# A change to a kernel

A Trainium2 kernel in Tile for eight cores. Each change is traced through the code before it is run; then its result is given, and at the end why.

## The inputs

From the reference program:

~~~python
kernel_name = 'mk_prb_d1_jaxref_r8_367c42'
_drawn_inputs = setup_float32
def setup_float32(seed: int=0):
    np.random.seed(seed)
    _w = jnp.asarray
    def _L0_attn_setup():
        import jax, jax.numpy as jnp
        import numpy as np
        EMBED_DIM = 128
        NUM_HEADS = 16
        D_K = EMBED_DIM // NUM_HEADS
        B, T = (4, 256)
        key = jax.random.key(0)
        k_x, k_wqkv, k_wo = jax.random.split(key, 3)
        x = jax.random.normal(k_x, (B, T, EMBED_DIM), dtype=jnp.float32)
        std = np.sqrt(2.0 / EMBED_DIM).astype(np.float32)
        W_qkv = jax.random.normal(k_wqkv, (EMBED_DIM, 3 * EMBED_DIM), dtype=jnp.float32) * std
        b_qkv = jnp.zeros((3 * EMBED_DIM,), dtype=jnp.float32)
        W_o = jax.random.normal(k_wo, (EMBED_DIM, EMBED_DIM), dtype=jnp.float32) * std
        b_o = jnp.zeros((EMBED_DIM,), dtype=jnp.float32)
        return {'x': x, 'W_qkv': W_qkv, 'b_qkv': b_qkv, 'W_o': W_o, 'b_o': b_o}
    _L0_attn_in = _L0_attn_setup()
    def _L0_ffn_setup():
        import jax, jax.numpy as jnp
        import numpy as np
        B, S, D, F, E, K = (2, 256, 128, 256, 8, 2)
        key = jax.random.key(0)
        ks = jax.random.split(key, 5)
        scale = 0.02
        return {'x': jax.random.normal(ks[0], (B, S, D), dtype=jnp.float32), 'Wg': jax.random.normal(ks[1], (E, D), dtype=jnp.float32) * scale, 'W1': jax.random.normal(ks[2], (E, F, D), dtype=jnp.float32) * scale, 'W2': jax.random.normal(ks[3], (E, F, D), dtype=jnp.float32) * scale, 'W3': jax.random.normal(ks[4], (E, D, F), dtype=jnp.float32) * scale}
    _L0_ffn_in = _L0_ffn_setup()
    _d = {'L0_attn_x': _L0_attn_in['x'], 'L0_attn_W_qkv': _L0_attn_in['W_qkv'], 'L0_attn_b_qkv': _L0_attn_in['b_qkv'], 'L0_attn_W_o': _L0_attn_in['W_o'], 'L0_attn_b_o': _L0_attn_in['b_o'], 'L0_ffn_Wg': _L0_ffn_in['Wg'], 'L0_ffn_W1': _L0_ffn_in['W1'], 'L0_ffn_W2': _L0_ffn_in['W2'], 'L0_ffn_W3': _L0_ffn_in['W3']}
    _x0 = _d['L0_attn_x']
    _d['L0_attn_x'] = jax.random.normal(jax.random.fold_in(jax.random.key(0), 1), (4, 512, 128), dtype=_x0.dtype)
    del _x0
    return _d
def setup_float32(seed=0):
    import zlib
    import numpy as np
    out = dict(_drawn_inputs(seed))
    spreads = {'L0_attn_b_qkv': (0.0, 0.1), 'L0_attn_b_o': (0.0, 0.345)}
    factors = {'L0_ffn_Wg': 8.0, 'L0_ffn_W1': 8.0, 'L0_ffn_W2': 8.0, 'L0_ffn_W3': 8.0}
    for name, (base, spread) in spreads.items():
        noise = np.random.default_rng([zlib.crc32(name.encode()), seed]).standard_normal(out[name].shape)
        drawn = base * np.exp(spread * noise) if base else spread * noise
        out[name] = jnp.asarray(drawn.astype(out[name].dtype))
    for name, factor in factors.items():
        out[name] = (out[name] * factor).astype(out[name].dtype)
    return out
def setup_inputs():
    return {k: jnp.asarray(v).astype(jnp.bfloat16) for k, v in setup_float32(0).items()}
~~~

## The kernel

This version passes the check below.

~~~python
import ml_dtypes
import numpy as np
import concourse.bass as bass
from concourse import mybir
from concourse.kernels.custom_comms.operand import get_peer_info
from concourse.libnrt import ArmIdentity, TRN2_NUM_CORES_PER_NODE
BF = mybir.dt.bfloat16
F32 = mybir.dt.float32
I32 = mybir.dt.int32
ACT = mybir.ActivationFunctionType
ALU = mybir.AluOpType
AX = mybir.AxisListType
ENG = mybir.EngineType
T, D, H, DK, E, F = 512, 128, 16, 8, 8, 256
NEG = -1.0e30
SCALE = float(DK) ** -0.5
SUM_LO, SUM_HI = 1.0e-18, 1.0e18
N_ARMS = 4 * TRN2_NUM_CORES_PER_NODE
def input_shard_spec():
    return {
        "L0_attn_x": (("core_a", "core_b"), None, None),
    }
def _chip(arm):
    first = int(arm) // 8 * 8
    cores = [ArmIdentity(k, n=N_ARMS) for k in range(first, first + 8)]
    return [c.pa for c in sorted(cores, key=lambda c: c.logical % 8)]
def _engines(src, dst):
    return get_peer_info(src, dst).peer_dma_mask.bit_count()
def _constants():
    iota = np.tile(np.arange(8, dtype=np.float32), (128, 1))
    hmx = np.zeros((128, 8, 64), np.float32)
    hmx[np.arange(128), (np.arange(128) // DK) % 8, :] = 1.0
    k = np.arange(128)[:, None, None]
    p = np.arange(2)[None, :, None]
    i = np.arange(64)[None, None, :]
    keep = (k <= 2 * i + p).astype(np.float32).reshape(128, 128)
    q = np.arange(128)[:, None, None]
    k = np.arange(256)[None, None, :]
    tri = np.where(k > 2 * q + p, NEG, 0.0).astype(np.float32)
    cb = np.concatenate([keep, iota], axis=1)
    return cb, hmx, tri
def kernel(tc, ins, outs):
    nc = tc.nc
    x = ins["L0_attn_x"]
    wqkv, bqkv = ins["L0_attn_W_qkv"], ins["L0_attn_b_qkv"]
    wo, bo = ins["L0_attn_W_o"], ins["L0_attn_b_o"]
    wg, w1, w2, w3 = ins["L0_ffn_Wg"], ins["L0_ffn_W1"], ins["L0_ffn_W2"], ins["L0_ffn_W3"]
    out = outs[0]
    cb_np, hmx_np, tri_np = _constants()
    cb_d = nc.inline_tensor(cb_np.astype(ml_dtypes.bfloat16), name="const_cb")
    hmx_d = nc.inline_tensor(hmx_np.astype(ml_dtypes.bfloat16), name="const_hm")
    tri_d = nc.inline_tensor(tri_np.astype(ml_dtypes.bfloat16), name="const_tri")
    with (
        tc.sbuf_pool(name="sb", bufs=1) as sb,
        tc.psum_pool(name="ps", bufs=2) as ps,
        tc.psum_pool(name="ms", bufs=3) as ms,
        tc.psum_pool(name="ps1", bufs=1) as ps1,
        nc.allow_low_precision(reason="bf16 operands"),
    ):
        order = tc.manual_schedule(engines={ENG.PE, ENG.DVE, ENG.Activation, ENG.Pool})
        order.__enter__()
        x_sb = sb.tile([128, 4, D], BF, name="x_sb")
        wqkv_sb = sb.tile([128, 384], BF, name="wqkv_sb")
        hmx = sb.tile([128, 8, 64], BF, name="hmx")
        cbt = sb.tile([128, 136], BF, name="cbt")
        xq = sb.tile([128, 2, 2, D], BF, name="xq")
        w1T = sb.tile([128, 1, E * F], BF, name="w1T")
        w2T = sb.tile([128, 1, E * F], BF, name="w2T")
        w3T = sb.tile([128, 2, E * D], BF, name="w3T")
        wo_sb = sb.tile([128, D], BF, name="wo_sb")
        bo_sb = sb.tile([1, D], BF, name="bo_sb")
        tri = sb.tile([128, 2, 256], BF, name="tri")
        nc.sync.dma_start(out=x_sb[:, 0:2], in_=x[0, 0:256].rearrange("(j p) d -> p j d", p=128))
        nc.scalar.preload_act_table_set("natural_log_exp_and_others")
        nc.scalar.dma_start(out=wqkv_sb[:], in_=wqkv[:, :])
        nc.sync.dma_start(out=x_sb[:, 2:4], in_=x[0, 256:512].rearrange("(j p) d -> p j d", p=128))
        nc.sync.dma_start(out=hmx[:], in_=hmx_d[:, :, :])
        nc.sync.dma_start(out=cbt[:], in_=cb_d[:, :])
        nc.sync.dma_start_transpose(out=w1T[:], in_=w1.rearrange("e f d -> (e f) d"))
        nc.sync.dma_start_transpose(out=w2T[:], in_=w2.rearrange("e f d -> (e f) d"))
        nc.sync.dma_start_transpose(out=w3T[:], in_=w3.rearrange("e d f -> (e d) f"))
        nc.sync.dma_start(out=tri[:], in_=tri_d[:, :, :])
        iota = cbt[:, 128:136]
        keep2 = cbt[:, 0:128].rearrange("k (p i) -> k p i", p=2)
        ident = sb.tile([128, 128], BF, name="ident")
        center = sb.tile([128, 128], BF, name="center")
        nc.vector.memset(ident[:], 0.0)
        nc.gpsimd.affine_select(
            out=ident[:], in_=ident[:], compare_op=ALU.not_equal, fill=1.0, base=0, pattern=[[-1, 128]],
            channel_multiplier=1,
        )
        zero = sb.tile([128, 512], BF, name="zero")
        nc.vector.memset(zero[:], 0.0)
        eps = sb.tile([128, 1], F32, name="eps")
        nc.vector.memset(eps[:], 1e-5)
        ones = sb.tile([128, 128], BF, name="ones")
        nc.vector.memset(ones[:], 1.0)
        pid = nc.vector.partition_id()
        par = nc.vector.snap(pid % 2, min_val=0, max_val=1)
        bqv = sb.tile([128, 2], BF, name="bqv")
        nc.gpsimd.dma_start(out=bqv[:], in_=bqkv.rearrange("(s p) -> p s", s=3)[:, 0::2])
        wg_sb = sb.tile([8, D], BF, name="wg_sb")
        nc.gpsimd.dma_start(out=wg_sb[:], in_=wg[:, :])
        nc.gpsimd.dma_start(
            out=xq[:].rearrange("q a c d -> q a (c d)"), in_=x[0].rearrange("(a q c) d -> q a (c d)", a=2, c=2)
        )
        nc.gpsimd.dma_start(out=wo_sb[:], in_=wo[:, :])
        nc.gpsimd.dma_start(out=bo_sb[:], in_=bo[:].rearrange("(o d) -> o d", o=1))
        P = sb.tile([128, 4, H, 4, 64], BF, name="P")
        vaug = sb.tile([128, 4, H, DK + 1], BF, name="vaug")
        recv = sb.tile([128, 4, 2, 2, D], BF, name="recv")
        bq = sb.tile([128, 1], F32, name="bq")
        bv = sb.tile([128, 128], BF, name="bv")
        KT = sb.tile([128, 512], BF, name="KT")
        selv = sb.tile([128, 64], BF, name="selv")
        nc.vector.tensor_copy(
            selv[:].unsqueeze(2), ident[:].rearrange("p (i c) -> p i c", c=2)[:, :, bass.ds(par, 1)]
        )
        nc.vector.tensor_scalar(center[:], ident[:], -1.0 / D, None, op0=ALU.add)
        nc.gpsimd.memset(vaug[:, :, :, DK : DK + 1], 1.0)
        nc.gpsimd.tensor_copy(bq[:], bqv[:, 0:1])
        nc.gpsimd.tensor_copy(bv[:], bqv[:, 1:2].to_broadcast([128, 128]))
        nc.gpsimd.memset(P[:, 1, :, 0, :], 0.0)
        bank = ps1.tile([128, 512], F32, name="bank")
        av = bank[:, 0:288].rearrange("p (a h d) -> p a h d", a=2, h=H)
        av0 = nc.tensor.matmul(
            bank[:], lhsT=zero[:, 0:128], rhs=zero[:], start=True, stop=False, skip_group_check=True,
        )
        def after(ins, first):
            tc.add_manual_dep(
                ins.ins, first.ins.name,
                mybir.DependencyInfo(mybir.DependencyClass.NoSync, mybir.DependencyReason.DATA),
                reason="psum group order",
            )
        def accumulate(dst, first, lhsT, rhs):
            m = nc.tensor.matmul(dst, lhsT=lhsT, rhs=rhs, start=False, stop=False, skip_group_check=True)
            after(m, first)
        def spin(n, w=224):
            for _ in range(n):
                accumulate(bank[:, 288 : 288 + w], av0, zero[:, 0:128], zero[:, 0:w])
        spin(7)
        st = sb.tile([128, 4, 6], F32, name="st")
        mv = sb.tile([128, 4, 2], F32, name="mv")
        lnv = sb.tile([128, 4], F32, name="lnv")
        rstd = sb.tile([128, 4], F32, name="rstd")
        rsb = sb.tile([128, 4], BF, name="rsb")
        def stats(a):
            for j in (2 * a, 2 * a + 1):
                nc.vector.bn_stats(st[:, j, :], x_sb[:, j, :])
            for j in (2 * a, 2 * a + 1):
                nc.vector.bn_aggr(mv[:, j, :], st[:, j, :])
        def inverse_std(a):
            two = slice(2 * a, 2 * a + 2)
            nc.scalar.activation(lnv[:, two], mv[:, two, 1], ACT.Ln, bias=eps[:])
            return two
        rT = sb.tile([128, 4, 128], BF, name="rT")
        xro = sb.tile([128, 2, 128], BF, name="xro")
        xoT = sb.tile([128, 2, 128], BF, name="xoT")
        rso = sb.tile([128, 2, 128], BF, name="rso")
        rsk = sb.tile([128, 4, 128], BF, name="rsk")
        wc = sb.tile([128, 384], BF, name="wc")
        wcq = ms.tile([128, 128], F32, name="wcq", tag="ms")
        rtp0 = ms.tile([128, 2, 128], BF, name="rtp0", tag="ms")
        rbp0 = ms.tile([128, 128], F32, name="rbp0", tag="ms")
        wck = ps.tile([128, 256], F32, name="wck", tag="sc")
        k0 = ps.tile([128, 256], F32, name="k0", tag="sc")
        def flip_x(a, dst):
            for f in range(2):
                nc.tensor.transpose(dst[:, f, :], x_sb[:, 2 * a + f, :], ident[:])
        def mine(dst, src):
            nc.vector.tensor_copy(
                dst.rearrange("p (f i) -> p f i", f=2).unsqueeze(3),
                src.rearrange("p f (i c) -> p f i c", c=2)[:, :, :, bass.ds(par, 1)],
            )
        qT = sb.tile([128, 256], BF, name="qT")
        QE = sb.tile([128, 8, 4, 64], BF, name="QE")
        def scale_q(a, q):
            dst = qT[:, 128 * a : 128 * a + 128]
            nc.vector.tensor_tensor(dst, q, rso[:, a, :], op=ALU.mult)
        def bias_q(a):
            dst = qT[:, 128 * a : 128 * a + 128]
            nc.vector.tensor_scalar(dst, dst, bq[:], SCALE, op0=ALU.add, op1=ALU.mult)
        def expand_q(t, eng=nc.vector):
            eng.tensor_tensor(
                QE[:, :, t, :], qT[:, 64 * t : 64 * t + 64].unsqueeze(1).to_broadcast([128, 8, 64]), hmx[:],
                op=ALU.mult,
            )
        keep = sb.tile([128, 64], BF, name="keep")
        def scores(j, t, between=None):
            scale = rstd[:, j : j + 1] if t < 2 else 1.0
            s = ps.tile([128, 2, 8, 64], F32, name="s", tag="sc")
            for r in range(2):
                rows = slice(64 * r, 64 * r + 64)
                nc.tensor.matmul(
                    s[:, r, :, :], lhsT=KT[rows, 128 * j : 128 * j + 128], rhs=QE[rows, :, t, :],
                    start=True, stop=True,
                )
            if between is not None:
                between()
            nc.scalar.activation(
                P[:, j, :, t, :], s[:].rearrange("p r h i -> p (r h) i"), ACT.Exp, scale=scale
            )
        def mask(j, eng=nc.vector):
            eng.tensor_tensor(
                P[:, j, :, j, :], P[:, j, :, j, :], keep[:].unsqueeze(1).to_broadcast([128, H, 64]), op=ALU.mult
            )
        def attend(a, j):
            for h in range(H):
                accumulate(
                    av[:, a, h, :], av0, P[:, j, h, 2 * a : 2 * a + 2, :].rearrange("p t i -> p (t i)"),
                    vaug[:, j, h, :],
                )
        rs = sb.tile([128, 2, H], F32, name="rs")
        rcp = sb.tile([128, 2, H], F32, name="rcp")
        at = sb.tile([128, 2, H, DK], BF, name="at")
        fine = sb.tile([128, 2, 2, H], F32, name="fine")
        good = sb.tile([128, 2, H], BF, name="good")
        def normalize():
            nc.vector.tensor_copy(rs[:], av[:, :, :, DK])
            nc.vector.reciprocal(rcp[:], rs[:])
            nc.vector.tensor_tensor(
                at[:], av[:, :, :, 0:DK], rcp[:].unsqueeze(3).to_broadcast([128, 2, H, DK]), op=ALU.mult
            )
        atT = sb.tile([128, 2, 128], BF, name="atT")
        xr = sb.tile([128, 2, D], F32, name="xr")
        def turn():
            atp = ms.tile([128, 2, 128], BF, name="atp", tag="ms")
            for a in range(2):
                nc.tensor.transpose(atp[:, a, :], at[:, a, :, :].rearrange("p h d -> p (h d)"), ident[:])
            nc.vector.tensor_copy(atT[:], atp[:])
        xoc = sb.tile([128, 2, D], F32, name="xoc")
        def residual():
            t = ms.tile([128, D], F32, name="cst", tag="ms")
            nc.tensor.matmul(t[:], lhsT=ones[0:1, :], rhs=bo_sb[:], start=True, stop=False)
            nc.tensor.matmul(t[:], lhsT=bv[:], rhs=wo_sb[:], start=False, stop=True)
            yield
            nc.vector.tensor_tensor(
                xoc[:].unsqueeze(2), t[:].unsqueeze(1).unsqueeze(1).to_broadcast([128, 2, 1, D]),
                xq[:, :, bass.ds(par, 1), :], op=ALU.add,
            )
        def project():
            yo = ms.tile([128, 2, D], F32, name="yo", tag="ms")
            for a in range(2):
                nc.tensor.matmul(yo[:, a, :], lhsT=atT[:, a, :], rhs=wo_sb[:], start=True, stop=True)
            nc.vector.tensor_tensor(xr[:], yo[:], xoc[:], op=ALU.add)
        wgT = sb.tile([128, 8], BF, name="wgT")
        wgc = sb.tile([128, 2, 8], BF, name="wgc")
        gate = sb.tile([128, 2, 8], BF, name="gate")
        rsn = sb.tile([128, 2], F32, name="rsn")
        m8 = sb.tile([128, 2, 8], F32, name="m8")
        i8 = sb.tile([128, 2, 8], mybir.dt.uint32, name="i8")
        i8f = sb.tile([128, 2, 2], F32, name="i8f")
        dm = sb.tile([128, 2], F32, name="dm")
        e2 = sb.tile([128, 2], F32, name="e2")
        pr = sb.tile([128, 2, 2], F32, name="pr")
        pick = sb.tile([128, 2, 2, 8], F32, name="pick")
        rslo = sb.tile([128, 4], BF, name="rslo")
        def gating_scores():
            gps = ms.tile([128, 3, 8], F32, name="gps", tag="ms")
            for a in range(2):
                for k in range(2):
                    nc.tensor.matmul(gps[:, a, :], lhsT=xro[:, a, :], rhs=wgc[:, k, :], start=k == 0, stop=k == 1)
                for f in range(2):
                    for k, part in enumerate((rsb, rslo)):
                        nc.tensor.matmul(
                            gps[64 * f : 64 * f + 64, 2, a : a + 1], lhsT=selv[:],
                            rhs=part[:, 2 * a + f : 2 * a + f + 1], start=k == 0, stop=k == 1,
                        )
            return gps
        def gating_steps(gps):
            for a in range(2):
                nc.vector.max(m8[:, a, :], gps[:, a, :])
            nc.vector.tensor_copy(rsn[:], gps[:, 2, 0:2])
            yield
            nc.vector.tensor_tensor(dm[:], m8[:, :, 1], m8[:, :, 0], op=ALU.subtract)
            for a in range(2):
                nc.vector.max_index(i8[:, a, :], m8[:, a, :], gps[:, a, :])
            yield
            nc.vector.tensor_tensor(dm[:], dm[:], rsn[:], op=ALU.mult)
            nc.vector.tensor_copy(i8f[:], i8[:, :, 0:2])
            yield
        def gating_exp():
            nc.scalar.activation(e2[:], dm[:], ACT.Exp)
        def weight_steps():
            nc.vector.tensor_scalar(pr[:, :, 0], e2[:], 1.0, None, op0=ALU.add)
            nc.vector.tensor_tensor(
                pick[:], iota.unsqueeze(1).unsqueeze(1).to_broadcast([128, 2, 2, 8]),
                i8f[:].unsqueeze(3).to_broadcast([128, 2, 2, 8]), op=ALU.is_equal,
            )
            yield
            nc.vector.reciprocal(pr[:, :, 0], pr[:, :, 0])
            yield
            nc.vector.tensor_tensor(pr[:, :, 1], pr[:, :, 0], e2[:], op=ALU.mult)
            yield
            nc.vector.tensor_tensor(pick[:], pick[:], pr[:].unsqueeze(3).to_broadcast([128, 2, 2, 8]), op=ALU.mult)
            yield
            nc.vector.tensor_tensor(gate[:], pick[:, :, 0, :], pick[:, :, 1, :], op=ALU.add)
        xe = sb.tile([128, E, 2, 128], BF, name="xe")
        def gate_x(half):
            gb = ms.tile([128, 4, 2, 128], BF, name="gb", tag="ms")
            for n in range(4):
                for a in range(2):
                    e = 4 * half + n
                    nc.tensor.transpose(gb[:, n, a, :], gate[:, a, e : e + 1].to_broadcast([128, 128]), ident[:])
            nc.vector.tensor_tensor(
                xe[:, 4 * half : 4 * half + 4, :, :], gb[:], xoT[:].unsqueeze(1).to_broadcast([128, 4, 2, 128]),
                op=ALU.mult,
            )
        def exp_std(dst, two):
            nc.scalar.activation(dst[:, two], lnv[:, two], ACT.Exp, scale=-0.5)
        stats(0)
        flip_x(0, rtp0)
        spin(1)
        nc.tensor.matmul(wcq[:], lhsT=center[:], rhs=wqkv_sb[:, 0:128], start=True, stop=True)
        nc.tensor.matmul(wck[:], lhsT=center[:], rhs=wqkv_sb[:, 128:384], start=True, stop=True)
        nc.scalar.copy(rT[:, 0:2, :], rtp0[:])
        two = inverse_std(0)
        exp_std(rsb, two)
        nc.scalar.copy(wc[:, 128:384], wck[:])
        exp_std(rstd, two)
        mine(xro[:, 0, :], rT[:, 0:2, :])
        nc.vector.tensor_copy(wc[:, 0:128], wcq[:])
        spin(1)
        rtp1 = ms.tile([128, 2, 128], BF, name="rtp1", tag="ms")
        flip_x(1, rtp1)
        for f in range(2):
            nc.tensor.matmul(
                rbp0[:, 64 * f : 64 * f + 64], lhsT=rsb[:, f : f + 1].to_broadcast([128, 128]), rhs=selv[:],
                start=True, stop=True,
            )
        for j in (2, 3):
            nc.vector.bn_stats(st[:, j, :], x_sb[:, j, :])
        nc.scalar.copy(rT[:, 2:4, :], rtp1[:])
        q0 = ms.tile([128, 128], F32, name="q0", tag="ms")
        nc.tensor.matmul(q0[:], lhsT=wc[:, 0:128], rhs=xro[:, 0, :], start=True, stop=True)
        nc.tensor.matmul(k0[:], lhsT=wc[:, 128:256], rhs=rT[:, 0:2, :], start=True, stop=True)
        nc.vector.tensor_copy(rso[:, 0, :], rbp0[:])
        for j in (2, 3):
            nc.vector.bn_aggr(mv[:, j, :], st[:, j, :])
        two = inverse_std(1)
        nc.scalar.copy(KT[:, 0:256], k0[:])
        exp_std(rsb, two)
        exp_std(rstd, two)
        nc.gpsimd.tensor_tensor(rslo[:], rstd[:], rsb[:], op=ALU.subtract)
        nc.gpsimd.memset(P[:, 3, :, 2, :], 0.0)
        k1 = ms.tile([128, 256], F32, name="k1", tag="ms")
        nc.tensor.matmul(k1[:], lhsT=wc[:, 128:256], rhs=rT[:, 2:4, :], start=True, stop=True)
        spin(4)
        scale_q(0, q0[:])
        mine(xro[:, 1, :], rT[:, 2:4, :])
        nc.vector.tensor_copy(keep[:].unsqueeze(1), keep2[:, bass.ds(par, 1), :])
        bias_q(0)
        def spread_keys(a):
            t = ms.tile([128, 2, 128], BF, name=f"rbp{a}", tag="ms")
            for f in range(2):
                j = 2 * a + f
                nc.tensor.transpose(t[:, f, :], rsb[:, j : j + 1].to_broadcast([128, 128]), ident[:])
            return t
        q1 = ms.tile([128, 144], F32, name="q1", tag="ms")
        rbp1 = spread_keys(1)
        nc.tensor.matmul(q1[:, 128:136], lhsT=wg_sb[:], rhs=ident[0:8, 0:8], start=True, stop=True)
        expand_q(0)
        nc.vector.tensor_copy(wgT[:], q1[:, 128:136])
        scores(0, 0)
        nc.tensor.matmul(q1[:, 136:144], lhsT=center[:], rhs=wgT[:], start=True, stop=True)
        nc.vector.tensor_copy(rsk[:, 2:4, :], rbp1[:])
        expand_q(1)
        nc.vector.tensor_copy(wgc[:, 0, :], q1[:, 136:144])
        mine(rso[:, 1, :], rsk[:, 2:4, :])
        nc.vector.tensor_tensor(wgc[:, 1, :], q1[:, 136:144], wgc[:, 0, :], op=ALU.subtract)
        spin(2)
        scores(0, 1)
        nc.tensor.matmul(q1[:, 0:128], lhsT=wc[:, 0:128], rhs=xro[:, 1, :], start=True, stop=True)
        nc.vector.tensor_tensor(KT[:, 256:512], k1[:], rsk[:, 2:4, :].rearrange("p f k -> p (f k)"), op=ALU.mult)
        scale_q(1, q1[:, 0:128])
        gps = gating_scores()
        steps = gating_steps(gps)
        bias_q(1)
        next(steps)
        next(steps)
        next(steps)
        scores(1, 1, gating_exp)
        expand_q(2)
        mask(0, nc.gpsimd)
        xc = ms.tile([128, 256], F32, name="xc", tag="ms")
        nc.tensor.matmul(xc[:], lhsT=center[:], rhs=xro[:].rearrange("p a i -> p (a i)"), start=True, stop=True)
        vps = ms.tile([128, 4, H, DK], F32, name="vps", tag="ms")
        for j in range(4):
            nc.tensor.matmul(vps[:, j, :, :], lhsT=rT[:, j, :], rhs=wc[:, 256:384], start=True, stop=True)
        spin(3)
        scores(2, 2)
        rbp2 = spread_keys(0)
        rest = residual()
        next(rest)
        steps = weight_steps()
        next(steps)
        nc.vector.tensor_tensor(
            xoT[:].rearrange("p a i -> p (a i)"), xc[:], rso[:].rearrange("p a i -> p (a i)"), op=ALU.mult
        )
        next(steps)
        expand_q(3)
        next(steps)
        nc.vector.tensor_copy(rsk[:, 0:2, :], rbp2[:])
        next(steps)
        nc.vector.tensor_tensor(
            KT[:, 0:256], KT[:, 0:256], rsk[:, 0:2, :].rearrange("p f k -> p (f k)"), op=ALU.mult
        )
        for _ in steps:
            pass
        nc.vector.tensor_tensor(
            vaug[:, :, :, 0:DK], vps[:], rstd[:].unsqueeze(2).unsqueeze(3).to_broadcast([128, 4, H, DK]), op=ALU.mult
        )
        mask(1, nc.gpsimd)
        for _ in rest:
            pass
        scores(3, 3)
        spin(2)
        scores(0, 2)
        gate_x(0)
        scores(1, 2)
        gate_x(1)
        mask(2, nc.gpsimd)
        mask(3, nc.gpsimd)
        nc.gpsimd.memset(recv[:], 0.0)
        def first(a, quad):
            h1 = ps.tile([128, 4, 2, 128], F32, name="h1", tag="sc")
            for n in range(4):
                for s in range(2):
                    nc.tensor.matmul(
                        h1[:, n, s, :], lhsT=w1T[:, 0, (8 * quad + 2 * n + s) * 128 : (8 * quad + 2 * n + s + 1) * 128], rhs=xoT[:, a, :], start=True, stop=True
                    )
            return h1
        def silu(h1, lo, hi):
            sl = sb.tile([128, hi - lo, 2, 128], BF, name="sl", bufs=6)
            nc.scalar.activation(sl[:], h1[:, lo:hi], ACT.Silu)
            return sl
        def second(a, pair, h2=None):
            if h2 is None:
                h2 = ms.tile([128, 2, 2, 128], F32, name="h2", tag="ms")[:]
            for n in range(2):
                for s in range(2):
                    e = 2 * pair + n
                    nc.tensor.matmul(
                        h2[:, n, s, :], lhsT=w2T[:, 0, (2 * e + s) * 128 : (2 * e + s + 1) * 128], rhs=xe[:, e, a, :], start=True, stop=True
                    )
            return h2
        def hidden(sl, h2, eng=nc.vector):
            hid = sb.tile([128, 2, 2, 128], BF, name="hid", bufs=8)
            eng.tensor_tensor(hid[:], sl, h2, op=ALU.mult)
            return hid
        def third(a, pair, hid):
            for n in range(2):
                for s in range(2):
                    accumulate(accs[a], starts[a], hid[:, n, s, :], w3T[:, s, (2 * pair + n) * D : (2 * pair + n + 1) * D])
        kept = {}
        def keep_second(a, pair):
            h2 = second(a, pair)
            kept[a, pair] = sb.tile([128, 2, 2, 128], BF, name=f"h2_{a}{pair}")
            nc.vector.tensor_copy(kept[a, pair][:], h2)
        sl, hid, h1 = {}, {}, {}
        def hide(a, pair, eng=nc.vector):
            hid[a, pair] = hidden(
                sl[a, pair // 2][:, 2 * (pair % 2) : 2 * (pair % 2) + 2], kept[a, pair][:], eng
            )
        accs = [bank[:, 384:512], None]
        starts = [av0, None]
        scores(0, 3)
        attend(0, 0)
        scores(1, 3)
        keep_second(0, 0)
        keep_second(0, 1)
        scores(2, 3)
        nc.scalar.preload_act_table_set("silu_and_others")
        keep_second(0, 2)
        h1[0, 0] = first(0, 0)
        sl[0, 0] = silu(h1[0, 0], 0, 4)
        attend(0, 1)
        h1[0, 1] = first(0, 1)
        sl[0, 1] = silu(h1[0, 1], 0, 4)
        keep_second(0, 3)
        attend(1, 0)
        keep_second(1, 0)
        attend(1, 1)
        h1[1, 0] = first(1, 0)
        sl[1, 0] = silu(h1[1, 0], 0, 4)
        hide(0, 0)
        hide(0, 1, nc.gpsimd)
        attend(1, 3)
        h1[1, 1] = first(1, 1)
        sla = silu(h1[1, 1], 0, 2)
        slb = silu(h1[1, 1], 2, 4)
        attend(1, 2)
        hide(0, 2)
        hide(0, 3, nc.gpsimd)
        normalize()
        third(0, 0, hid[0, 0])
        keep_second(1, 1)
        third(0, 1, hid[0, 1])
        turn()
        third(0, 2, hid[0, 2])
        hide(1, 0)
        project()
        hide(1, 1, nc.gpsimd)
        nc.gpsimd.tensor_scalar(fine[:, 0], rs[:], SUM_LO, None, op0=ALU.is_ge)
        nc.gpsimd.tensor_scalar(fine[:, 1], rs[:], SUM_HI, None, op0=ALU.is_le)
        nc.gpsimd.tensor_tensor(good[:], fine[:, 0], fine[:, 1], op=ALU.mult)
        cnt = sb.tile([1, 1], I32, name="cnt")
        cntf = sb.tile([1, 1], F32, name="cntf")
        cpc = sb.tile([1, 32], F32, name="cpc")
        h2l = ps.tile([128, 2, 2, 2, 128], F32, name="h2l", tag="sc")
        kept[1, 3] = sb.tile([128, 2, 2, 128], BF, name="h2_13")
        second(1, 2, h2l[:, 0])
        hid[1, 2] = hidden(sla[:], h2l[:, 0])
        second(1, 3, h2l[:, 1])
        nc.scalar.copy(kept[1, 3][:], h2l[:, 1])
        hid[1, 3] = hidden(slb[:], kept[1, 3][:])
        third(0, 3, hid[0, 3])
        accs[1] = ms.tile([128, D], F32, name="acc", tag="ms")[:]
        starts[1] = nc.tensor.matmul(
            accs[1], lhsT=zero[:, 0:128], rhs=zero[:, 0:128], start=True, stop=False, skip_group_check=True
        )
        third(1, 0, hid[1, 0])
        third(1, 1, hid[1, 1])
        third(1, 2, hid[1, 2])
        cps = ms.tile([1, 32], F32, name="cps", tag="ms")
        nc.tensor.matmul(cps[:], lhsT=ones[:, 0:1], rhs=good[:].rearrange("p a h -> p (a h)"), start=True, stop=True)
        nc.scalar.activation(cpc[:], cps[:], ACT.Copy, accum_out=cntf[:])
        nc.scalar.copy(cnt[:], cntf[:])
        third(1, 3, hid[1, 3])
        order.__exit__(None, None, None)
        count = nc.values_load(
            cnt[0:1, 0:1], min_val=0, max_val=4096,
        )
        with tc.If(count < 2 * H * 128):
            with tc.For_i(0, 8, 1) as hh:
                qs = sb.tile([128, 256], BF, name="qs")
                nc.vector.tensor_copy(
                    qs[:].unsqueeze(1), QE[:, bass.ds(hh, 1), :, :].rearrange("p h t i -> p h (t i)")
                )
                for g in range(2):
                    rows = slice(64 * g, 64 * g + 64)
                    for a in range(2):
                        n = 2 * a + 2
                        sf = ps.tile([128, 2, 256], F32, name="sf", tag="sc")
                        nc.tensor.matmul(
                            sf[:, 0 : a + 1].rearrange("q a k -> q (a k)"),
                            lhsT=qs[rows, 128 * a : 128 * a + 128],
                            rhs=KT[rows, 0 : 256 * (a + 1)], start=True, stop=True,
                        )
                        sm = sb.tile([128, 2, 256], F32, name="sm", tag="sm")
                        if a:
                            nc.vector.tensor_copy(sm[:, 0, :], sf[:, 0, :])
                        nc.vector.tensor_tensor(
                            sm[:, a, :].unsqueeze(1), sf[:, a, :].unsqueeze(1),
                            tri[:, bass.ds(par, 1), :], op=ALU.add,
                        )
                        mx = sb.tile([128, 1], F32, name="mx", tag="mx")
                        nc.vector.tensor_reduce(
                            mx[:], sm[:, 0 : a + 1, :].rearrange("q a k -> q (a k)"), axis=AX.X, op=ALU.max
                        )
                        nc.vector.tensor_scalar(mx[:], mx[:], -1.0, None, op0=ALU.mult)
                        pf = sb.tile([128, 512], BF, name="pf", tag="pf")
                        nc.scalar.activation(
                            pf[:, 0 : 256 * (a + 1)],
                            sm[:, 0 : a + 1, :].rearrange("q a k -> q (a k)"), ACT.Exp, bias=mx[:],
                        )
                        pt = ps.tile([128, 4, 128], BF, name="pt", tag="sc")
                        for j in range(n):
                            nc.tensor.transpose(pt[:, j, :], pf[:, 128 * j : 128 * j + 128], ident[:])
                        pts = sb.tile([128, 4, 128], BF, name="pts", tag="pts")
                        nc.vector.tensor_copy(pts[:, 0:n, :], pt[:, 0:n, :])
                        avf = ps.tile([128, DK + 1], F32, name="avf", tag="sc")
                        for j in range(n):
                            nc.tensor.matmul(
                                avf[:], lhsT=pts[:, j, :],
                                rhs=vaug[:, j, bass.ds(hh + 8 * g, 1), :].rearrange("p h d -> p (h d)"),
                                start=j == 0, stop=j == n - 1,
                            )
                        rf = sb.tile([128, 1], F32, name="rf", tag="rf")
                        nc.vector.reciprocal(rf[:], avf[:, DK : DK + 1])
                        nc.vector.tensor_scalar(
                            at[:, a, bass.ds(hh + 8 * g, 1), :].rearrange("p h d -> p (h d)"), avf[:, 0:DK], rf[:],
                            None, op0=ALU.mult,
                        )
            turn()
            project()
        o = sb.tile([128, 2, D], BF, name="o")
        for a in range(2):
            nc.vector.tensor_tensor(o[:, a, :], accs[a], xr[:, a, :], op=ALU.add)
        with tc.collective(
            replica_groups=[list(range(8))], shared_outs=[recv[:]], sems=1
        ) as cc:
            (arrived,) = cc.sems
            for arm in tc.SwitchCoreId([ENG.Pool], n=N_ARMS):
                rank = arm.logical % 8
                cores = _chip(arm)
                if rank:
                    peer = get_peer_info(arm.pa, cores[0])
                    for a in range(2):
                        cc.remote_dma(
                            recv[:, rank // 2, a, rank % 2, :], o[:, a, :], remote_sem=arrived,
                            pid=peer.peer_pid, routing_id=peer.peer_routing_id,
                            dma_engine_mask=peer.peer_dma_mask,
                        )
                else:
                    cc.wait_entry_barrier(synchronizes=[recv[:]])
                    cc.wait_inc(arrived, 2 * sum(_engines(c, arm.pa) for c in cores[1:]), acquire=[recv[:]])
        ov = out.rearrange("b (a q p) d -> q b a p d", a=2, p=2)
        nc.sync.dma_start(out=ov[:, 0, :, 0, :], in_=o[:])
        nc.scalar.dma_start(out=ov[:, 0, :, 1, :], in_=recv[:, 0, :, 1, :])
        nc.sync.dma_start(
            out=ov[:, 1:4].rearrange("q b a p d -> q (b a) (p d)"),
            in_=recv[:, 1:4].rearrange("q b a p d -> q (b a) (p d)"),
        )
~~~

## The check

Each version is built for the chip and then run in the instruction-level simulator with its race detector on. The run must end, and the outputs must be finite and agree with the reference within bounds. A version can fail by a data race, a semaphore race, a deadlock, NaN or inf, wrong values, a read of memory that it has not written, or a refusal by the build. The simulator fills memory that was never written with NaN and refuses most reads of bytes that still belong to an earlier tile. Tile gives a tile its slot at its first write; tiles of one tag take their slots in the order in which the code first writes them, while other ready work may be reordered; a deadlock over slots is found when the kernel is built.

## Change 1, to the kernel above

~~~diff
--- before.py
+++ after.py
@@ -421,7 +421,7 @@
         gate_x(1)
         mask(2, nc.gpsimd)
         mask(3, nc.gpsimd)
-        nc.gpsimd.memset(recv[:], 0.0)
+        nc.gpsimd.memset(recv[:, :, :, :, 0:2], 0.0)
         def first(a, quad):
             h1 = ps.tile([128, 4, 2, 128], F32, name="h1", tag="sc")
             for n in range(4):
@@ -481,52 +481,52 @@
         attend(1, 0)
         keep_second(1, 0)
         attend(1, 1)
+        keep_second(1, 1)
+        attend(1, 3)
         h1[1, 0] = first(1, 0)
         sl[1, 0] = silu(h1[1, 0], 0, 4)
         hide(0, 0)
         hide(0, 1, nc.gpsimd)
-        attend(1, 3)
+        attend(1, 2)
         h1[1, 1] = first(1, 1)
         sla = silu(h1[1, 1], 0, 2)
         slb = silu(h1[1, 1], 2, 4)
-        attend(1, 2)
         hide(0, 2)
         hide(0, 3, nc.gpsimd)
         normalize()
+        h2l = ps.tile([128, 2, 2, 2, 128], F32, name="h2l", tag="sc")
+        second(1, 2, h2l[:, 0])
+        second(1, 3, h2l[:, 1])
+        turn()
         third(0, 0, hid[0, 0])
-        keep_second(1, 1)
         third(0, 1, hid[0, 1])
-        turn()
-        third(0, 2, hid[0, 2])
         hide(1, 0)
         project()
-        hide(1, 1, nc.gpsimd)
+        third(0, 2, hid[0, 2])
         nc.gpsimd.tensor_scalar(fine[:, 0], rs[:], SUM_LO, None, op0=ALU.is_ge)
         nc.gpsimd.tensor_scalar(fine[:, 1], rs[:], SUM_HI, None, op0=ALU.is_le)
         nc.gpsimd.tensor_tensor(good[:], fine[:, 0], fine[:, 1], op=ALU.mult)
+        hide(1, 1, nc.gpsimd)
         cnt = sb.tile([1, 1], I32, name="cnt")
         cntf = sb.tile([1, 1], F32, name="cntf")
         cpc = sb.tile([1, 32], F32, name="cpc")
-        h2l = ps.tile([128, 2, 2, 2, 128], F32, name="h2l", tag="sc")
         kept[1, 3] = sb.tile([128, 2, 2, 128], BF, name="h2_13")
-        second(1, 2, h2l[:, 0])
         hid[1, 2] = hidden(sla[:], h2l[:, 0])
-        second(1, 3, h2l[:, 1])
         nc.scalar.copy(kept[1, 3][:], h2l[:, 1])
         hid[1, 3] = hidden(slb[:], kept[1, 3][:])
         third(0, 3, hid[0, 3])
-        accs[1] = ms.tile([128, D], F32, name="acc", tag="ms")[:]
-        starts[1] = nc.tensor.matmul(
-            accs[1], lhsT=zero[:, 0:128], rhs=zero[:, 0:128], start=True, stop=False, skip_group_check=True
-        )
-        third(1, 0, hid[1, 0])
-        third(1, 1, hid[1, 1])
-        third(1, 2, hid[1, 2])
         cps = ms.tile([1, 32], F32, name="cps", tag="ms")
         nc.tensor.matmul(cps[:], lhsT=ones[:, 0:1], rhs=good[:].rearrange("p a h -> p (a h)"), start=True, stop=True)
         nc.scalar.activation(cpc[:], cps[:], ACT.Copy, accum_out=cntf[:])
         nc.scalar.copy(cnt[:], cntf[:])
+        accs[1] = ms.tile([128, D], F32, name="acc", tag="ms")[:]
+        starts[1] = nc.tensor.matmul(
+            accs[1], lhsT=zero[:, 0:128], rhs=zero[:, 0:128], start=True, stop=False, skip_group_check=True
+        )
+        third(1, 0, hid[1, 0])
+        third(1, 2, hid[1, 2])
         third(1, 3, hid[1, 3])
+        third(1, 1, hid[1, 1])
         order.__exit__(None, None, None)
         count = nc.values_load(
             cnt[0:1, 0:1], min_val=0, max_val=4096,
~~~

### Trace

1. The hunks, in diff order:
   - The Pool `memset` of `recv` covers `[:, :, :, :, 0:2]` instead of the whole tile.
   - `keep_second(1, 1)` and `attend(1, 3)` move before `first(1, 0)`, and `attend(1, 2)` before `first(1, 1)`.
   - `h2l` (tag "sc") and its two `second` calls move before `turn()`.
   - `third(0, 2)` goes behind `project()`, and Pool's `hide(1, 1)` behind `good`.
   - `cps` (tag "ms") comes before `acc`, and `third(1, 1)` comes last.

2. "sc" slots. There are two slots of 4 × 2 × 128 × 4 = 4096 bytes, two banks each. The order is h1[0,0], h1[0,1], h1[1,0], h1[1,1], h2l. Can `h2l` block PE? It needs the release of h1[1,0], whose reader `sl[1, 0] = silu(...)` is already on ACT, behind PE work that is also earlier. The slot therefore frees without anything later on PE.

3. "ms" slots. There are three. The late order is h2(1,0), h2(1,1), atp, yo, cps, acc. The readers of the h2 tiles are DVE copies ahead of `normalize`. The reader of atp is the copy into `atT`, and that of yo is the add into `xr`. When acc arrives, atp is already read. Inside the `If`, `turn` and `project` take two more tiles while acc stays live, and the other two slots serve them. No cycle.

4. Queue order across engines. PE runs second(1,2), second(1,3), the turn transposes, third(0,0), third(0,1), project, third(0,2). DVE runs hide(0,0), hide(0,2), normalize, the turn copy, hide(1,0), the project add. Pool runs hide(0,1), hide(0,3), the `fine` and `good` ops, hide(1,1).
   - third(0,1) needs Pool's first hide, which needs sl[0,0] and kept[0,1], both earlier.
   - `fine` needs `rs` from normalize.
   - third(1,1) needs the last Pool hide, which needs kept[1,1], copied early on DVE.
   
   Every edge points backwards.

5. Accumulation groups. `third(0, *)` adds into `bank[:, 384:512]`, started by `av0`; earlier spins added zeros there. acc has its own start before all four `third(1, *)`. Does `start=True` for cps clear acc's bits? The Trainium skill's PSUM page confines the clear to one bank and its written quadrants, and cps has a different bank. The sum order of pairs 0, 2, 3, 1 changes only rounding.

6. `h2l` halves. Each `h2l[:, k]` is 2 × 2 × 128 × 4 = 2048 bytes, one bank. DVE reads half 0 while ACT copies half 1, so the banks differ. Both PE writes precede the reads by data dependency.

7. `attend(1, 3)` earlier. It reads P[:, 3, :, 2:4]: column 2 from the Pool memset, column 3 from scores(3,3) and mask(3). All are issued before the new place. `attend(1, 2)` likewise has scores(2,2), scores(2,3) and mask(2).

8. `recv`. Its shape is [128, 4, 2, 2, 128]. The memset now writes columns 0 and 1 of each 128-wide row; columns 2 to 127 get nothing from it. Who else writes? `cc.remote_dma(recv[:, rank // 2, a, rank % 2, :], ...)` is sent by ranks 1 to 7 to `cores[0]`. On rank 0, slots (0,1), (1,0), (1,1), (2,0), (2,1), (3,0) and (3,1) are filled for both a. The reads `recv[:, 0, :, 1, :]` and `recv[:, 1:4]` are exactly those, so rank 0 is complete after its `wait_inc`.

9. Ranks 1 to 7. The two output DMAs that read `recv` stand outside `SwitchCoreId` and run on every core. No peer addresses these cores' `recv`. Row recv[:, 1, 0, 0, :] on rank 3 thus holds 2 zeros and 126 elements never written, and the sync DMA copies them to `out`. The old memset made that row finite; now it is the simulator's NaN. Does `wait_inc(..., acquire=[recv[:]])` help? It lies in the `else` branch for rank 0 and writes nothing elsewhere. No later write covers the columns.

10. Could those outputs be ignored? Ranks 1 to 7 previously put zeros in the gathered batches, so their values cannot be what is compared. Whether finiteness is tested on them is left out of the printed lines. The check names finite outputs and reads of unwritten memory as failures.

11. Weighing. The reordering closes on slots, banks and queue edges. The narrowed memset leaves NaN going into `out` on seven cores on every schedule. The forecast is a non-finite value there, with uncertainty over whether those cores' outputs count.

Verdict before the run: it produces NaN or inf (chance of passing: 42 in 100).

### Result

The version read memory that it had not written, or went out of bounds.

~~~text
concourse.bass_interp.WorkerFailure: Worker process crashed during simulation: 4 (exit code 1), 7 (exit code 1)
Worker 4 raised RuntimeError: Attempt to read data for sbuf tensor recv_152 (id: 26) accessed memory that's partially uninitialized
(The other workers' errors are in this exception's `raised`, and on stderr.)
~~~

## Trying a fix

Step 9 already found this fault: on ranks 1 to 7 nothing but the Pool `memset` writes `recv`, and that now covers columns 0 and 1 of each 128-wide row. The message names `recv_152` as partially uninitialized on worker 4, with worker 7 also crashed. The repair must write all 128 columns before the output DMAs read them.

~~~diff
--- before.py
+++ after.py
@@ -422,5 +422,5 @@
         mask(2, nc.gpsimd)
         mask(3, nc.gpsimd)
-        nc.gpsimd.memset(recv[:, :, :, :, 0:2], 0.0)
+        nc.gpsimd.memset(recv[:], 0.0)
         def first(a, quad):
             h1 = ps.tile([128, 4, 2, 128], F32, name="h1", tag="sc")
~~~

The full `memset` gives every core finite bytes in all of `recv`, and rank 0 overwrites its seven peer slots after the entry barrier, as in the passing kernel. The remaining risk is the reordering that the crash may have hidden: the early `h2l`, the `cps` slot before `acc`, and `third(1, 1)` last. Steps 2 to 7 close those on slots, banks and queue edges, so a pass is likely. Chance of passing: 88 in 100.

The patched version passed the check.

The run confirms that the whole-tile `memset` clears the refusal and that the rest of the change passes with it. The patched version was not run on a chip. The patch cures the fault and gives up only the narrowed fill. "rank 0 overwrites its seven peer slots" is false: ranks 1 to 7 send those rows.

## Why change 1 failed

The check decides the case: a `dma_start`'s read of SBUF bytes that were never written is refused, on whichever core it runs. Before the change, `nc.gpsimd.memset(recv[:], 0.0)` protected the output DMAs on the cores that no peer addresses.

On a chip (not run), rank 0 would still have complete data, while the other cores would copy leftover bytes to `out`. Those cores put only zeros from `recv` there even in the passing kernel, so likely only the checker objects; how outputs are gathered is not printed.

The trace in hindsight. The cause was right, but not the manner of failure. Steps 8 and 9 decided it.

Step 9 is false in "the sync DMA copies them to `out`": the simulator refused such a read, so no value was passed on. Step 11 repeats it in "leaves NaN going into `out`" and "a non-finite value there", and the verdict in "it produces NaN or inf": the run stopped at a read.

Step 10 rested on left-out lines about which outputs count. The result settles that doubt: the refusal comes at the read, whatever is compared later. The reordering that steps 2 to 7 traced stayed in the patched version, which passed.

To carry over. When a fill of a receive buffer is narrowed, list for every core, not just the receiving rank, who writes each byte before the reads placed after the core switch. A `dma_start`'s read of unwritten SBUF bytes is refused there even if that core's result is not needed.
